# A change to a kernel

A Trainium2 kernel in Tile. Each change is traced through the code before it is run; then its result is given, and at the end why.

## The inputs

From the reference program:

~~~python
kernel_name = 'mk_decoder_preln_d4_seqx_r8_5da453'
~~~

The reference program's inputs, by name, type and shape:

~~~text
x: float32 [32, 128, 128]
ctx_1024: float32 [32, 128, 128]
mask_BxS2_ik0: int32 [32, 128]
mask_BxSxS2_fk0: float32 [32, 128, 128]
L0_attn_in_proj_w: float32 [800, 128]
L0_attn_conv_w: float32 [512, 4]
L0_attn_conv_b: float32 [512]
L0_attn_dt_bias: float32 [32]
L0_attn_A_log: float32 [32]
L0_attn_D_skip: float32 [32]
L0_attn_norm_w: float32 [256]
L0_attn_out_proj_w: float32 [128, 256]
L0_attn_ln_w: float32 [128]
L0_attn_ln_b: float32 [128]
L0_xattn_Wq1: float32 [128, 512]
L0_xattn_Wk1: float32 [128, 512]
L0_xattn_Wv1: float32 [128, 512]
L0_xattn_Wk2: float32 [128, 512]
L0_xattn_Wv2: float32 [128, 512]
L0_xattn_Wo: float32 [512, 128]
L0_xattn_bo: float32 [128]
L0_ffn_gate_w: float32 [16, 128]
L0_ffn_gate_bias: float32 [16]
L0_ffn_Wg: float32 [16, 64, 128]
L0_ffn_Wu: float32 [16, 64, 128]
L0_ffn_Wd: float32 [16, 128, 64]
L0_ffn_Ws_g: float32 [128, 128]
L0_ffn_Ws_u: float32 [128, 128]
L0_ffn_Ws_d: float32 [128, 128]
L1_attn_Wc_down: float32 [128, 64]
L1_attn_Wq_up: float32 [64, 128]
L1_attn_Wkv_up: float32 [64, 16]
L1_attn_Wc_proj: float32 [128, 128]
L1_xattn_Wq: float32 [128, 128]
L1_xattn_bq: float32 [128]
L1_xattn_Wk: float32 [128, 128]
L1_xattn_bk: float32 [128]
L1_xattn_Wv: float32 [128, 128]
L1_xattn_bv: float32 [128]
L1_xattn_Wo: float32 [128, 128]
L1_xattn_bo: float32 [128]
L1_ffn_rw1: float32 [128, 128]
L1_ffn_rb1: float32 [128]
L1_ffn_rw2: float32 [128, 8]
L1_ffn_rb2: float32 [8]
L1_ffn_ew1: float32 [8, 128, 256]
L1_ffn_eb1: float32 [8, 256]
L1_ffn_ew2: float32 [8, 256, 128]
L1_ffn_eb2: float32 [8, 128]
L2_attn_wq: float32 [128, 128]
L2_attn_bq: float32 [128]
L2_attn_wk: float32 [128, 128]
L2_attn_bk: float32 [128]
L2_attn_wv: float32 [128, 128]
L2_attn_bv: float32 [128]
L2_xattn_wq: float32 [128, 128]
L2_xattn_wk: float32 [128, 128]
L2_xattn_wv: float32 [128, 128]
L2_xattn_fc_w: float32 [128, 128]
L2_xattn_fc_b: float32 [128]
L2_xattn_rel_table: float32 [511, 16]
L2_ffn_Wr: float32 [128, 8]
L2_ffn_Wu: float32 [7, 128, 512]
L2_ffn_Wg: float32 [7, 128, 512]
L2_ffn_Wd: float32 [7, 512, 128]
L2_ffn_Wu_s: float32 [128, 512]
L2_ffn_Wg_s: float32 [128, 512]
L2_ffn_Wd_s: float32 [512, 128]
L3_attn_key_param: float32 [1, 32, 128]
L3_attn_Wq: float32 [128, 128]
L3_attn_bq: float32 [128]
L3_attn_Wk: float32 [128, 128]
L3_attn_bk: float32 [128]
L3_attn_Wv: float32 [128, 128]
L3_attn_bv: float32 [128]
L3_attn_Wo: float32 [128, 128]
L3_attn_bo: float32 [128]
L3_xattn_Wout: float32 [128, 128]
L3_xattn_bout: float32 [128]
L3_ffn_weight_q: int8 [128, 128]
L3_ffn_weight_scale: float32 [128]
L3_ffn_bias: float32 [128]
~~~

## The kernel

This version passes the check below. Parts that the changes do not touch are left out, as marked.

~~~python
from contextlib import ExitStack
import numpy as np
import concourse.bacc as bacc
import concourse.bass as bass
import concourse.tile as tile
from concourse import mybir
from concourse.bass_utils import run_bass_kernel_spmd
F32 = mybir.dt.float32
BF16 = mybir.dt.bfloat16
I32 = mybir.dt.int32
I8 = mybir.dt.int8
AF = mybir.ActivationFunctionType
ALU = mybir.AluOpType
AX = mybir.AxisListType
PSUM = bass.MemoryType.PSUM
B, S, D = 32, 128, 128
VALS = 6
CBLS = 4
HALF = B * S // 2
G = 8
J = 4
UNIT = 1536
EPS = 1e-5
NEG = -(2.0**99)
class Columns:
    def __init__(self):
        self.at, self.parts, self.n = {}, [], 0
    def add(self, name, a):
        a = np.asarray(a)
        assert a.ndim == 2 and a.shape[0] <= 128, (name, a.shape)
        self.at[name] = (a.shape[0], self.n, a.shape[1])
        self.parts.append(a)
        self.n += a.shape[1]
    def array(self, rows=128):
        out = np.zeros((rows, self.n), np.float32)
# ... lines 36 to 38 left out
    def view(self, t, name, rows=None):
        r, c, n = self.at[name]
        return t[0 : rows or r, c : c + n]
def constants():
    p = np.arange(128)
    c = Columns()
    c.add("ident", np.eye(128))
    c.add("upper", (p[:, None] <= p[None, :]) * 1.0)
    c.add("ones4", np.broadcast_to(np.repeat(np.eye(4), 8, 1).reshape(1, -1), (128, 128)))
    head = p // 32 * 8 + p % 8
    c.add("spread", (head[:, None] == np.arange(256)[None, :] // 8) * (p[:, None] % 32 // 8 == 1) * 1.0)
    c.add("count", np.broadcast_to(np.arange(40), (128, 40)))
    c.add("row", p[:, None] * 1.0)
    c.add("hm16", (p[:, None] // 8 == np.arange(16)[None, :]) * 1.0)
    c.add("n4", (p[:, None] % 32 // 8 == np.arange(4)[None, :]) * 1.0)
    c.add("m4", (p[:, None] // 32 == np.arange(4)[None, :]) * 1.0)
    k = p % 32
    c.add("means", (p[:, None] // 32 == p[None, :] // 32) * (k[:, None] <= k[None, :]) / (k[None, :] + 1.0))
    c.add("minus", -1.0 * (k[:, None] == 0))
    for e in (4, 8, 16):
# ... lines 59 to 65 stand in the diff
    c.add("causalT", np.where(p[None, :] < p[:, None], NEG, 0.0))
    return c
def split(w):
    n = w.shape[0] // 128
    return w.reshape(n, 128, -1).transpose(1, 0, 2).reshape(128, -1)
def by_slot(w):
    o = np.zeros((w.shape[0], 4, 4, 4, 8), np.float32)
    for n in range(4):
        o[:, n, :, n] = w.reshape(-1, 4, 4, 8)[:, :, n]
    return o.reshape(-1, 512)
def layout(i):
# ... lines 77 to 83 stand in the diff
    first.add("norm_w", split(i["L0_attn_norm_w"][:, None]))
    first.add("D", split(np.repeat(i["L0_attn_D_skip"], 8)[:, None]))
    first.add("flip", np.eye(128)[::-1])
    p, q = np.arange(128), np.arange(64)
    first.add("hm24", (p[:, None] % 8 == np.arange(8)[None, :]) * (p[:, None] % 32 < 24) * 1.0)
# ... lines 89 to 97 stand in the diff
    wide.add("x0_bo", i["L0_xattn_bo"][None])
    rows.add("L3_attn_bv", i["L3_attn_bv"][None])
    for name in ("L2_attn_bv", "L1_ffn_rb2", "L1_xattn_bv", "L1_xattn_bo", "L2_xattn_fc_b", "L3_attn_bo", "L3_xattn_bout"):
        wide.add(name, i[name][None])
    small.add("a1_down", i["L1_attn_Wc_down"])
    small.add("a1_q", i["L1_attn_Wq_up"])
    small.add("a1_k", np.tile(i["L1_attn_Wkv_up"][:, :8], (1, 16)))
# ... lines 105 to 118 left out
    for name in ("L1_xattn_bq", "L2_attn_bq", "L2_attn_bk", "L3_attn_bq", "L3_attn_bk", "L1_ffn_rb1"):
        small.add(name, i[name][:, None])
    small.add("x1_bk", i["L1_xattn_bk"][:, None])
    small.add("f1_eb1", split(i["L1_ffn_eb1"].reshape(-1)[:, None]))
    small.add("f1_eb2", np.tile(i["L1_ffn_eb2"], (3, 1)))
# ... lines 124 to 129 left out
    units = []
    def unit(*parts):
        n = sum(a.shape[1] for a in parts)
        units.append(np.concatenate([*parts, np.zeros((128, UNIT - n), np.float32)], 1))
    unit(i["L0_xattn_Wq1"], i["L0_xattn_Wk1"], i["L0_xattn_Wk2"])
    unit(i["L0_xattn_Wv1"], i["L0_xattn_Wv2"], split(i["L0_xattn_Wo"]))
    unit(i["L0_ffn_Wg"].transpose(2, 0, 1).reshape(128, 1024))
    unit(i["L0_ffn_Wu"].transpose(2, 0, 1).reshape(128, 1024))
    unit(split(i["L0_ffn_Wd"].transpose(0, 2, 1).reshape(1024, 128)))
    up = i["L1_ffn_ew1"].transpose(1, 0, 2).reshape(128, 2048)
    down = split(i["L1_ffn_ew2"].reshape(2048, 128))
    unit(up[:, :1024])
    unit(up[:, 1024:], down[:, :512])
    unit(down[:, 512:])
    shared = (i["L2_ffn_Wu_s"], i["L2_ffn_Wg_s"], split(i["L2_ffn_Wd_s"]))
    unit(*shared)
    experts = [(i["L2_ffn_Wu"][e], i["L2_ffn_Wg"][e], split(i["L2_ffn_Wd"][e])) for e in range(7)] + [shared]
    experts = np.concatenate([np.concatenate(parts, 1) for parts in experts], 0)
    return first, small, wide, rows, np.concatenate(units, 1), experts
class Ordered:
    def __init__(self, tc, engine):
        self.tc, self.engine, self.kept, self.last, self.made = tc, engine, False, None, None
    def keep(self, kept):
        self.kept, self.last = kept, None
    def __getattr__(self, name):
        f = getattr(self.engine, name)
        def call(*args, **kwargs):
            d = self.made = f(*args, **kwargs)
            if self.kept:
                if self.last is not None:
                    info = mybir.DependencyInfo(mybir.DependencyClass.NoSync, mybir.DependencyReason.DATA)
                    self.tc.add_manual_dep(d.ins, self.last.name, info, reason="the order of the program")
                if "dma" not in name:
                    self.last = d.ins
            return d
        return call
def program(ctx, tc, cols, x, ctxt, mask, drop, dfirst, dsmall, dwide, drows, dunits, dexperts, dconst, drel, dwq, out):
    nc = tc.nc
    V, A, T = (Ordered(tc, engine) for engine in (nc.vector, nc.scalar, nc.tensor))
    P, SY = Ordered(tc, nc.gpsimd), nc.sync
    cfirst, csmall, cwide, crows, cconst = cols
    const = ctx.enter_context(tc.tile_pool(name="const", bufs=1))
    units = ctx.enter_context(tc.tile_pool(name="units", bufs=4))
    big = ctx.enter_context(tc.tile_pool(name="big", bufs=1))
    mid = ctx.enter_context(tc.tile_pool(name="mid", bufs=1))
    sm = ctx.enter_context(tc.tile_pool(name="sm", bufs=4))
    dram = ctx.enter_context(tc.tile_pool(name="dram", bufs=1, space=bass.MemoryType.DRAM))
    pp = ctx.enter_context(tc.tile_pool(name="pp", bufs=2, space=PSUM))
    def ps(shape=(128, 512), dtype=F32):
        return pp.tile(list(shape), dtype, tag="ps", name="ps", bufs=2)
# ... lines 180 to 187 left out
    def gmid(shape=(128, 512), dtype=F32):
        return mid.tile(list(shape), dtype, tag="gmid", name="gmid", bufs=10)
    def bmid(shape=(128, 512)):
        return mid.tile(list(shape), F32, tag="bmid", name="bmid", bufs=5)
    def small(*shape):
        n = int(np.prod(shape))
        return sm.tile([128, *shape], F32, tag=f"s{n}", name="s", bufs=4 if n < 128 else 2)
    def follow(*engines):
        for e in (V, A, T, P):
            e.keep(e in engines)
    def mm(o, lhsT, rhs, start=True, stop=True):
        T.matmul(o, lhsT=lhsT, rhs=rhs, start=start, stop=stop)
    def turn_over(o, t):
        T.transpose(o, t, ident)
    def flat(t):
        return t.rearrange("p a b -> p (a b)")
    def bc(ap, axis, n):
        ap = ap.unsqueeze(axis)
        shape = list(ap.shape)
        shape[axis] = n
        return ap.to_broadcast(shape)
    turn = [0]
    def evac(o, p):
        turn[0] ^= 1
        if turn[0]:
            A.copy(o, p)
        else:
            V.tensor_copy(o, p)
# ... lines 216 to 236 stand in the diff
    W = {n: csmall.view(ws, n) for n in csmall.at}
    U = {}
    def load_units(*which):
        for u in which:
            t = units.tile([128, UNIT], F32, tag="unit", name=f"u{u}")
            SY.dma_start(out=t, in_=dunits[:, u * UNIT : (u + 1) * UNIT])
            U[u] = t
    ones1 = K["ones"][0:1, :]
    ones4 = K["ones4"]
    onesb = const.tile([128, 128], BF16, name="onesb")
    V.memset(onesb, 1.0)
    identb = const.tile([128, 128], BF16, name="identb")
# ... lines 249 to 256 stand in the diff
    wq8 = const.tile([128, 32], I32, name="wq8")
    wq = const.tile([128, 128], BF16, name="wq")
    def load_ctx(i):
        t = gmid((128, J, D))
        SY.dma_start(out=t, in_=ctxt[i * J : i * J + J].rearrange("b s d -> s b d"))
        return t
# ... lines 263 to 268 left out
    def norm(src, o, by=None, by2=None):
# ... lines 270 to 279 left out
        P.tensor_tensor(rs, rs, K["nhalf"], ALU.pow)
# ... lines 281 to 284 left out
    def norm_act(src, o):
# ... lines 286 to 291 left out
        P.tensor_tensor(rs, rs, K["nhalf"], ALU.pow)
        yield
        V.scalar_tensor_tensor(sh, mv[:, :, 0], -1.0, rs, ALU.mult, ALU.mult)
        for j in range(J):
            A.activation(o[:, j, :], src[:, j, :], AF.Identity, bias=sh[:, j : j + 1], scale=rs[:, j : j + 1])
        yield
    def layernorm_act(i):
        xn = mid.tile([128, J, D], F32, tag="xn", name="xn", bufs=2)
        steps = norm_act(xg[i], xn)
        next(steps)
        yield
        next(steps)
        xnT = mid.tile([128, 512], F32, tag="xnT", name="xnT", bufs=2)
        transposed(xn, xnT, A.copy)
        yield xnT
    def layernorm(i, xn=None, xnT=None):
        if xn is None:
            xn = mid.tile([128, J, D], F32, tag="xn", name="xn", bufs=2)
            xnT = mid.tile([128, 512], F32, tag="xnT", name="xnT", bufs=2)
        norm(xg[i], xn)
        transposed(xn, xnT, A.copy)
        return xn, xnT
    def normed(i):
        xn = mid.tile([128, J, D], F32, tag="xn", name="xn", bufs=2)
# ... lines 316 to 321 left out
        P.tensor_tensor(rs, rs, K["nhalf"], ALU.pow)
# ... lines 323 to 337 left out
    def first_k_steps(v, e, k, sel, n):
        tile_of = bmid if n * e * e <= 512 else bbig
# ... lines 340 to 365 left out
        tiles = [sm.tile([128, J, 128], BF16, tag="cbl", name="wparts", bufs=CBLS) for _ in range(2)]
# ... lines 367 to 384 left out
    def expand_keys(w, src, bias=None):
# ... lines 386 to 404 left out
        held, probs, turned, outs, ahead = {}, {}, {}, {}, {}
# ... lines 406 to 511 left out
    def attention16_turned(*layers):
        held, shifts, turned, sums, outs, ahead = {}, {}, {}, {}, {}, {}
        groups = len(layers) * G
        last = groups * J
# ... lines 516 to 539 left out
        def probabilities(n):
            g, j = n // J, n % J
            _, scale, _, _, _, extra, bias = layers[g // G]
# ... lines 543 to 614 left out
        def go_round(n, others, then):
            g, j = n // J, n % J
            if n + 2 < last:
# ... lines 618 to 625 left out
            if n >= last - 6:
                next(then, None)
            if n < last:
                weighted(n, 0)
            if n + 1 < last:
                probabilities(n + 1)
            if n < last:
                weighted(n, 1)
            if n + 2 < last:
# ... lines 635 to 638 left out
            next(others, None)
# ... lines 640 to 647 left out
    def linearT(w, src, bias=None, scale=1.0):
        p = ps()
        mm(p, w, src)
        o = gmid()
        if bias is not None:
            A.activation(o, p, AF.Identity, bias=bias, scale=scale)
        else:
            A.mul(o, p, scale)
        return o
    def head_values(src, w, bv):
        p, f = ps((128, J, 128)), bmid((128, J, 128))
        for j in range(J):
            mm(p[:, j], src[:, j * 128 : (j + 1) * 128], w)
        A.copy(f, p)
        tiles = []
        for j in range(J):
            v, fj = values_tile(), f[:, j].rearrange("p (r n e) -> p r n e", r=4, n=4)
            if bv is None:
                P.tensor_copy(diagonal(v), fj)
            else:
                P.tensor_tensor(diagonal(v), fj, bv.rearrange("p (r n e) -> p r n e", r=4, n=4), ALU.add)
            tiles.append(v)
# ... lines 670 to 716 stand in the diff
            p, z, t = ps((128, J, 128)), mid.tile([128, J, 128], F32, tag="val", name="z", bufs=VALS), bmid((128, J, 128))
            mm(flat(p), W0["zd"][:, b * 128 : b * 128 + 128], norms[g])
            A.copy(z, p)
            A.activation(t, z, AF.Tanh, scale=0.5)
            yield
            V.scalar_tensor_tensor(z, t, 1.0, z, ALU.add, ALU.mult)
            zs[g, b] = z
            yield
        def normalize(src, o):
            st, mv, kinds = small(J, 6), small(J, 2), small(4, J)
            rs, sh, more = (kinds[:, k] for k in range(3))
# ... lines 728 to 732 left out
            P.tensor_tensor(rs, rs, K["nhalf"], ALU.pow)
            yield
            V.scalar_tensor_tensor(sh, mv[:, :, 0], -1.0, rs, ALU.mult, ALU.mult)
            V.tensor_scalar(more, rs, 1.0, None, ALU.add)
            yield
            for j in range(J):
                A.activation(o[:, j, :], src[:, j, :], AF.Identity, bias=sh[:, j : j + 1], scale=rs[:, j : j + 1])
            yield
            for j in range(J):
                A.activation(src[:, j, :], src[:, j, :], AF.Identity, bias=sh[:, j : j + 1], scale=more[:, j : j + 1])
        def entry(g):
            xn = mid.tile([128, J, D], F32, tag="xn", name="xn", bufs=2)
            steps = normalize(xg[g], xn)
            for _ in range(3):
                next(steps)
                yield
            norms[g] = transposed(xn, mid.tile([128, 512], F32, tag="xnT", name="xnT", bufs=2), A.copy)
            yield
            next(steps, None)
            P.tensor_tensor(xg[g], xg[g], bc(WW["m_ln_b"], 1, J), ALU.add)
            yield
        def decays(g):
            xnT, side = norms[g], sides[g % 2]
# ... lines 756 to 758 left out
            for j in range(J):
                mm(p[:, j], xnT[:, j * 128 : (j + 1) * 128], W0["zd"][:, 256:288])
            V.tensor_tensor(dt, p, bc(WW["m_dt_bias"], 1, J), ALU.add)
            yield
            A.activation(dt, dt, AF.Tanh, scale=0.5)
            yield
            V.tensor_scalar(dt, dt, 0.0495, 0.0505, ALU.mult, ALU.add)
            V.tensor_tensor(dA, dt, bc(na, 1, J), ALU.mult)
            V.tensor_scalar(dt, dt, 1.0 / 16, None, ALU.mult)
            dA4 = dA.rearrange("p j (r n) -> p j r n", r=4)
            V.tensor_scalar(side[:, :, 0, :, 16:24], dA4, -1.0, None, ALU.mult)
            V.tensor_copy(side[0:64, :, 1, :, 0:8], dA4[0:64])
            V.tensor_copy(side[64:128, :, 1, :, 8:16], dA4[64:128])
            yield
            p = ps((64, J, 32))
            mm(p.rearrange("p j h -> p (j h)"), W0["past64"], dA[0:64].rearrange("p j h -> p (j h)"))
            A.activation(dte[0:64], p, AF.Exp)
# ... lines 776 to 779 left out
        def first(n):
            i, j = n // J, n % J
            side, B, C = sides[i % 2], convs[i, 2], convs[i, 3]
            dt, dte = dts[i]
            xt, xd, xe, right = xts[n % 2], xds[n % 3], xes[n % 3], rights[n % 2]
            p = ps((128, 320))
            left, edge = (side[:, j, k].rearrange("p r c -> p (r c)") for k in range(2))
            mm(p[:, 256:320], edge, W0["fold64"])
            mm(p[:, 128:256], left, W0["upper64"])
# ... lines 789 to 792 left out
            cbl = sm.tile([128, 384], F32, tag="cbl", name="cbl", bufs=CBLS)
            A.copy(cbl[:, 0:320], p)
            A.activation(cbl[:, 320:384], p[:, 256:320], AF.Exp)
            P.tensor_tensor(right, bc(cbl[:, 256:320], 1, 8), bc(W0["hm24"], 2, 64), ALU.mult)
            p = ps((128, 256))
            for c in range(2):
                turn_over(p[:, c * 128 : (c + 1) * 128], convs[i, c][:, j, :])
            A.copy(xt, p)
            P.tensor_tensor(diagonal(xd), xt.rearrange("p (a n e) -> p a n e", a=8, n=4),
# ... lines 802 to 816 stand in the diff
            for h in range(2):
# ... lines 818 to 824 stand in the diff
            if j == 0:
                sums[i] = [acc((128, 2, J, 64)) for _ in range(2)]
                offs[i] = gmid((128, 2, J, 64))
            for b in range(2):
                for k in range(4):
                    for r in range(4):
                        for ch in range(2):
                            rows = slice(64 * ch, 64 * ch + 64)
                            mm(sums[i][ch][32 * r : 32 * r + 32, b, j], flat(xd[rows, 4 * b + r, k]), m[rows, 16 * b + 4 * r + k],
                               k == 0, k == 3)
            p = ps((128, 2, 2, 64))
            for b in range(2):
                mm(p[:, 0, b], xe[:, 128 * b : 128 * b + 128], cbl[0:64, 64:128])
            for b in range(2):
                mm(p[:, 1, b], K["spread"][:, 128 * b : 128 * b + 128], cbl[:, 320:384])
            A.copy(cbl[:, 128:384], p.rearrange("p s b q -> p (s b q)"))
# ... lines 841 to 848 stand in the diff
                    at = slice(64 * ch, 64 * ch + 64)
                    V.scalar_tensor_tensor(y[:, :, at], convs[g, b][:, :, at], W0["D"][:, b : b + 1], sums[g][ch][:, b], ALU.mult, ALU.add)
# ... lines 851 to 871 stand in the diff
                mm(msp[:, j : j + 1], sq[0][:, j], K["ones"][:, 0:1])
            st, mv, rs = small(J, 6), small(J, 2), small(J)
            V.tensor_scalar(rs, msp, EPS / 256, EPS * 1e-5, ALU.mult, ALU.add)
            for j in range(J):
                V.bn_stats(st[:, j, :], ln[:, j, :])
            for j in range(J):
                V.bn_aggr(mv[:, j, :], st[:, j, :])
            V.tensor_tensor(rs, mv[:, :, 1], rs, ALU.add)
            P.tensor_tensor(rs, rs, K["nhalf"], ALU.pow)
            yield
            for j in range(J):
                V.scalar_tensor_tensor(ln[:, j, :], ln[:, j, :], rs[:, j : j + 1], WW["m_ln_w"], ALU.mult, ALU.mult)
            V.tensor_tensor(xg[g], xg[g], ln, ALU.add)
            yield
        def go(what, g, *more):
            if 0 <= g < G:
                key = what, g, *more
                if key not in late:
# ... lines 890 to 943 stand in the diff
            elif j == 2:
# ... lines 945 to 959 stand in the diff
            if 0 <= n + 1 < G * J:
                weighted(n + 1, 0)
            if 0 <= n < G * J:
                third(n)
# ... lines 964 to 985 stand in the diff
        next(lead)
        go(joined, G - 1)
        next(lead)
        go(joined, G - 1)
        follow()
        return late[joined, G - 1]
    def layer1():
        ua, ub = U[0], U[1]
        ctxs, normal, sources, keys, queries, values, probs, outs, heads = ({} for _ in range(9))
        def prepare(i, step):
# ... lines 996 to 998 left out
            else:
                transposed(ctxs.pop(i), ctxT[i], A.copy)
                sources[i] = turned_over(normal.pop(i))
                P.tensor_tensor(xg[i], xg[i], bc(WW["x0_bo"], 1, J), ALU.add)
        def project_in(n):
# ... lines 1004 to 1007 left out
            q, k = gmid((128, 4, 128)), keys[n // 2][:, n % 2]
            for w, src, o, copy in ((0, sources[i], q, A.copy), (1, sources[i], k[:, :, 0:128], V.tensor_copy),
                                    (2, ctxT[i], k[:, :, 128:256], A.copy)):
# ... lines 1011 to 1013 left out
                copy(o, p)
# ... lines 1015 to 1022 left out
        def scores(n, c2):
# ... lines 1024 to 1033 left out
            V.tensor_reduce(m, s.rearrange("p h c k -> p (h c) k"), AX.X, ALU.max)
            V.tensor_scalar(m, m, -0.125, None, ALU.mult)
            def exponentials():
                for half in range(2):
                    for k in range(2):
                        h = 4 * c2 + 2 * k + half
                        A.activation(pr[:, h, :], s[:, half, k, :], AF.Exp, bias=m[:, 2 * half + k : 2 * half + k + 1], scale=0.125,
# ... lines 1041 to 1077 left out
        last = G * J
# ... lines 1079 to 1138 left out
    def layer2():
# ... lines 1140 to 1187 left out
        def group(i, cwT, pick, then):
            xnT = heads.pop(i)[0]
            oT = acc()
            def up(c):
                block = slice(c * 128, (c + 1) * 128)
# ... lines 1193 to 1205 left out
            for c in range(9):
                block = slice(c * 128, (c + 1) * 128)
# ... lines 1208 to 1213 left out
                if c > 1 and i + 1 == G:
                    next(then, None)
# ... lines 1216 to 1220 left out
    def layer3():
        pasts = []
        for name in ("causal", "causalT"):
            rows, past = gmid((128, 4, 128)), sm.tile([128, 4, 128], BF16, tag="cbl", name="past", bufs=CBLS)
            _, at, n = cconst.at[name]
            for r in range(4):
                SY.dma_start(out=rows[32 * r : 32 * r + 32], in_=dconst[:, at : at + n].rearrange("(a p) k -> p a k", p=32))
            V.tensor_copy(past, rows)
            pasts.append(past)
        def corners(past, r):
            at = slice(32 * r, 32 * r + 32)
            return [(slice(32 * a, 32 * a + 32), identb[at, at], bc(past[at, a], 1, 4)) for a in range(4)]
        def before(i, h):
# ... lines 1234 to 1238 left out
            mm(p[0:64, :], W["a1_down"], xnT)
            lat = gmid((64, 512))
            A.copy(lat, p[0:64, :])
            def late():
                h["kT"] = linearT(W["a1_k"], lat)
                h["q"] = linearT(W["a1_q"], lat)
                h["k"], h["qx"] = gbig((128, 4, 512)), bbig((128, 4, 512))
                for n in range(4):
                    P.tensor_scalar(h["k"][:, n, :], h["kT"], K["n4"][:, n : n + 1], None, ALU.mult)
# ... lines 1248 to 1252 left out
            for n in range(4):
                V.tensor_scalar(h["qx"][:, n, :], h["q"], K["n4"][:, n : n + 1], None, ALU.mult)
# ... lines 1255 to 1257 left out
            for j in range(J):
                mm(pv[:, j, :], lat[:, j * 128 : (j + 1) * 128], W["a1_v"])
            A.copy(f, pv)
            P.tensor_copy(diagonal(v)[:, 0:J], bc(f, 2, 4))
            h["v"] = lambda j, r, n: flat(v[:, j, n])
        return before, 8**-0.5, lambda i, j, r: corners(pasts[0], r), W["a1_o"], None, lambda r: corners(pasts[1], r), None
    def layer4():
        masks = {}
        mi32, mb32 = small(128).bitcast(I32)[0:B], small(64).bitcast(BF16)[0:B]
        SY.dma_start(out=mi32, in_=mask)
        V.tensor_scalar(mb32, mi32, 0.0, -1e20, ALU.is_equal, ALU.mult)
# ... lines 1269 to 1276 stand in the diff
            yield
            mb = masks[i] = gmid((128, J * S), BF16)
            V.tensor_scalar(mb, mi, 0.0, -1e20, ALU.is_equal, ALU.mult)
            xnT = turned_over(xn)
            yield
            h["k"] = expand_keys(W["x1_Wk"], ctxT[i], W["x1_bk"])
            yield
            h["q"] = linearT(W["x1_Wq"], xnT, W["L1_xattn_bq"], 8**-0.5)
            yield
            h["v"] = head_values(ctxT[i], W["x1_Wv"], WW["L1_xattn_bv"])
# ... lines 1287 to 1289 left out
        return before, 1.0, extra, W["x1_Wo"], WW["L1_xattn_bo"], None, lambda i, j: hidden[:, i * J + j : i * J + j + 1]
    def layer5():
        heads = {}
        def front(i):
# ... lines 1294 to 1296 left out
            else:
                xn = mid.tile([128, J, D], F32, tag="xn", name="xn", bufs=2)
# ... lines 1299 to 1304 left out
            mm(p, W["f1_rw1"], xnT)
            hT = gmid()
            if i == 0:
                t = bmid()
                A.activation(hT, p, AF.Identity, bias=W["L1_ffn_rb1"])
                A.activation(t, hT, AF.Tanh, scale=0.5)
                yield
                V.scalar_tensor_tensor(hT, t, 1.0, hT, ALU.add, ALU.mult)
            else:
                A.activation(hT, p, AF.Silu, bias=W["L1_ffn_rb1"])
            lg = ps((128, J, 8))
            for j in range(J):
                mm(lg[:, j, :], hT[:, j * 128 : (j + 1) * 128], W["f1_rw2"])
            l, m = small(J, 8), small(J)
            V.scalar_tensor_tensor(l, lg, 1.0 if i else 0.5, bc(WW["L1_ffn_rb2"], 1, J), ALU.mult, ALU.add)
            yield
            sel = first_k(l, 8, 2)
            V.tensor_reduce(m, l, AX.X, ALU.max)
            V.tensor_tensor(l, l, bc(m, 2, 8), ALU.subtract)
            A.activation(l, l, AF.Exp)
            V.tensor_tensor(sel, sel, l, ALU.mult)
            V.tensor_reduce(m, sel, AX.X, ALU.add)
# ... lines 1327 to 1331 left out
        def setup():
            pick = picks(8)
            eb2 = W["f1_eb2"]
# ... lines 1335 to 1441 left out
        SY.dma_start(out=rel, in_=bass.AP(drel.tensor, 0, [[1, 128], [255, 16], [1, 128]]))
# ... lines 1443 to 1452 left out
    def layer8(side):
        N = G // 2
        TOKENS = (256, 128)[side]
        TILES = (HALF + 7 * (TOKENS - 1)) // TOKENS
        E = D + 1
        xs = dram.tile([TILES * TOKENS + HALF, E], F32, name=f"xs{side}", tag=f"xs{side}")
        ys = dram.tile([HALF + TILES * TOKENS, D], F32, name=f"ys{side}", tag=f"ys{side}")
        xs_rows = xs[0 : TILES * TOKENS].rearrange("(p n) e -> p n e", p=128)
        rows = TILES * TOKENS // 128
# ... lines 1462 to 1479 left out
        xnTs, sums, ins, mids, norms, blocks, got = {}, {}, {}, {}, {}, {}, {}
# ... lines 1481 to 1492 left out
            P.tensor_tensor(rs, rs, K["nhalf"], ALU.pow)
# ... lines 1494 to 1531 left out
        def place():
# ... lines 1533 to 1551 left out
            first = small(8)
# ... lines 1553 to 1579 left out
        def shared_up(i, c):
            block = slice(c * 128, (c + 1) * 128)
# ... lines 1582 to 1605 left out
            w = units.tile([128, UNIT], F32, tag="unit", name="we")
# ... lines 1607 to 1611 left out
            xt = sm.tile([128, half, E], F32, tag="cbl", name="xt", bufs=CBLS)
            SY.dma_start(out=xt, in_=xs[t * TOKENS : t * TOKENS + TOKENS].rearrange("(a p) e -> p a e", p=128))
            at = sm.tile([128, half], I32, tag="at", name="at", bufs=8)
            P.tensor_copy(at, xt[:, :, D].bitcast(I32))
            ins[t] = ins[t], xt, at
        def up(t):
# ... lines 1618 to 1624 left out
            for c2 in range(2):
                pa = two((128, 2, 2, TOKENS))
                for part in range(2):
                    for c in range(2):
                        block = slice(part * 512 + (2 * c2 + c) * 128, part * 512 + (2 * c2 + c) * 128 + 128)
# ... lines 1630 to 1657 left out
        def pieces():
            xTs, pas, hs, ps_x, ps_y, ats = {}, {}, {}, {}, {}, {}
            def early(k):
# ... lines 1661 to 1725 left out
            def weights():
                shared8[side] = units.tile([128, UNIT], F32, tag="unit", name="u8")
                SY.dma_start(out=shared8[side], in_=dunits[:, 8 * UNIT : 9 * UNIT])
# ... lines 1729 to 1766 left out
        ready, gate, route, place, send, shared, load, rows, up, down, collect, TILES, _ = layer8(0)
# ... lines 1768 to 1833 left out
        beside.append([lambda i=i: collect(i) for i in range(N)])
        beside.extend(pieces())
    def layer9():
# ... lines 1837 to 1850 left out
        zs, ordered = {}, {}
# ... lines 1852 to 1948 left out
        first, rest, later = beside
        total = len(rest)
        done = {}
        def one_more(between=()):
            early, late = rest.pop(0)
# ... lines 1954 to 1968 left out
        def go(key):
            f, i = key
            if key not in done:
                done[key] = f(i)
            next(done[key], None)
# ... lines 1974 to 1985 left out
        for slot, (i, n, todo) in enumerate(schedule):
# ... lines 1987 to 2013 left out
    def layer10(i):
        E = P if i < G - 1 else V
        c, dm = load_ctx(i), gmid((128, J, D))
        SY.dma_start(out=dm, in_=drop[i * J : i * J + J].rearrange("b q k -> q b k"))
# ... lines 2018 to 2034 left out
        for half in range(2):
            for j in (2 * half, 2 * half + 1):
                A.activation(pr[:, j], s[:, j], AF.Exp, bias=m[:, j : j + 1], scale=1.0 / 32, accum_out=den[:, j : j + 1])
# ... lines 2038 to 2041 left out
        prT = bmid()
        transposed(pr, prT, A.copy)
# ... lines 2044 to 2048 left out
        yT = gmid()
        A.copy(yT, o)
        yield
        p = ps((128, J, 128))
        for j in range(J):
            mm(p[:, j, :], yT[:, j * 128 : (j + 1) * 128], W["x3_W"])
# ... lines 2055 to 2057 left out
    def layer11(i):
        rnd = 1.5 * 2.0**23
        E = P if i < G - 1 else V
        xn = mid.tile([128, J, D], F32, tag="xn", name="xn", bufs=2)
        steps = norm_act(xg[i], xn)
        next(steps)
        yield
        next(steps)
        P.tensor_tensor(xg[i], xg[i], bc(WW["qbias"], 1, J), ALU.add)
        yield
        am, inv = small(J), small(J)
        V.tensor_reduce(am, xn, AX.X, ALU.max, apply_absolute_value=True)
# ... lines 2070 to 2072 left out
        q = bmid((128, J, D))
# ... lines 2074 to 2078 left out
        for j in range(J):
            T.transpose(t[:, j * 128 : (j + 1) * 128], q[:, j, :], ident)
        qT = gmid((128, 512), BF16)
# ... lines 2082 to 2084 left out
        o = bmid((128, J, D))
        for j in range(J):
            mm(p[:, j, :], qT[:, j * 128 : (j + 1) * 128], wq)
        yield
        for j in range(J):
            V.scalar_tensor_tensor(o[:, j, :], p[:, j, :], am[:, j : j + 1], WW["qscale"], ALU.mult, ALU.mult)
# ... lines 2091 to 2101 stand in the diff
    lead3, run3 = attention16_turned(layer3(), layer4())
    run2(lead3)
    lead5, run5, last6 = layer5()
    run3(iter(()), lead5)
    load_units(8)
    bias7, layer = layer7()
# ... lines 2108 to 2112 left out
def kernel(**inputs):
    i = {k: np.asarray(v) for k, v in inputs.items()}
    first, small, wide, rows, units, experts = layout(i)
    const = constants()
    arrays = {
# ... lines 2118 to 2121 left out
        "first": first.array(),
        "small": small.array(),
        "wide": wide.array(1),
        "rows": rows.array(1),
        "units": units,
        "experts": experts,
        "const": const.array(),
        "rel": i["L2_xattn_rel_table"][128:383].T,
        "wq": np.ascontiguousarray(i["L3_ffn_weight_q"].T).view(np.int32),
# ... lines 2131 to 2133 left out
    for name, a in arrays.items():
        a = np.ascontiguousarray(a)
        sent[f"in_{name}"] = a
        args.append(nc.dram_tensor(f"in_{name}", a.shape, mybir.dt.from_np(a.dtype), kind="ExternalInput").ap())
    args.append(nc.dram_tensor("out", (B, S, D), F32, kind="ExternalOutput").ap())
    with tile.TileContext(nc) as tc, ExitStack() as ctx:
        program(ctx, tc, (first, small, wide, rows, const), *args)
    r = run_bass_kernel_spmd(nc, [sent], core_ids=[0])
    return r.results[0]["out"]
~~~

## The check

Each version is built for the chip and then run in the instruction-level simulator with its race detector on. The run must end, and the outputs must be finite and agree with the reference within bounds. A version can fail by a data race, a semaphore race, a deadlock, NaN or inf, wrong values, a read of memory that it has not written, or a refusal by the build. The simulator fills memory that was never written with NaN and refuses most reads of bytes that still belong to an earlier tile. Tile gives a tile its slot at its first write; tiles of one tag take their slots in the order in which the code first writes them, while other ready work may be reordered; a deadlock over slots is found when the kernel is built.

## Change 1, to the kernel above

~~~diff
--- before.py
+++ after.py
@@ -59,7 +59,6 @@
         i = np.arange(e)
         c.add(f"tri{e}", np.broadcast_to(((i[None, :] < i[:, None]) * 1.0).reshape(1, -1), (128, e * e)))
     c.add("ones", np.ones((128, 128)))
-    c.add("nhalf", np.full((128, 4), -0.5))
     c.add("pick16", (p[:, None] % 16 == 4 * (p[:, None] // 32) + np.arange(4)[None, :]) * 1.0)
     c.kept = c.n
     c.add("causal", np.where(p[None, :] > p[:, None], NEG, 0.0))
@@ -77,7 +76,7 @@
     first, small, rows, wide = Columns(), Columns(), Columns(), Columns()
     w = i["L0_attn_in_proj_w"].T
     first.add("zd", np.concatenate([w[:, :256], w[:, 768:]], 1))
-    first.add("xbc", w[:, 256:768])
+    first.add("xbc", split(i["L0_attn_in_proj_w"][256:768]))
     first.add("out", split(i["L0_attn_out_proj_w"].T))
     first.add("cw", split(i["L0_attn_conv_w"]))
     first.add("cb", split(i["L0_attn_conv_b"][:, None]))
@@ -89,9 +88,10 @@
     first.add("upper64", (p[:, None] <= p[None, :]) * (p[:, None] // 64 == p[None, :] // 64) * 1.0)
     first.add("fold64", (p[:, None] % 64 <= q[None, :]) * 1.0)
     first.add("past64", (q[:, None] > q[None, :]) * 1.0)
-    first.add("acausal", np.where(q[None, :] < p[:, None] % 64, NEG, 0.0))
+    first.add("seen", (q[None, :] >= p[:, None] % 64) * 1.0)
     for name in ("A_log", "dt_bias", "ln_w", "ln_b"):
         wide.add("m_" + name, i["L0_attn_" + name][None])
+    wide.early = wide.n
     wide.add("gate_bias", i["L0_ffn_gate_bias"][None])
     wide.add("qscale", i["L3_ffn_weight_scale"][None])
     wide.add("qbias", i["L3_ffn_bias"][None])
@@ -216,21 +216,26 @@
     cs = const.tile([128, cconst.kept], F32, name="cs")
     K = {n: cconst.view(cs, n) for n in cconst.at if cconst.at[n][1] < cconst.kept}
     ident = K["ident"]
+    K["nhalf"] = const.tile([128, 4], F32, name="nhalf")
+    P.memset(K["nhalf"], -0.5)
     xg = []
     for i in range(G):
         t = const.tile([128, J, D], F32, name=f"x{i}")
         SY.dma_start(out=t, in_=x[i * J : i * J + J].rearrange("b s d -> s b d"))
         xg.append(t)
         if i == 0:
-            SY.dma_start(out=cs, in_=dconst[:, 0 : cconst.kept])
+            SY.dma_start(out=ident, in_=dconst[:, 0:128])
+            SY.dma_start(out=cs[:, 128:], in_=dconst[:, 128 : cconst.kept])
             w0 = units.tile([128, cfirst.n], F32, tag="unit", name="w0")
             A.dma_start(out=w0, in_=dfirst)
             ww = const.tile([128, cwide.n], F32, name="ww")
-            A.dma_start(out=ww, in_=dwide.to_broadcast([128, cwide.n]))
-            wr = const.tile([1, crows.n], F32, name="wr")
-            A.dma_start(out=wr, in_=drows)
+            A.dma_start(out=ww[:, 0 : cwide.early], in_=dwide[:, 0 : cwide.early].to_broadcast([128, cwide.early]))
+    taps = units.tile([128, UNIT], F32, tag="unit", name="taps")
+    SY.dma_start(out=ww[:, cwide.early :], in_=dwide[:, cwide.early :].to_broadcast([128, cwide.n - cwide.early]))
+    wr = const.tile([1, crows.n], F32, name="wr")
+    SY.dma_start(out=wr, in_=drows)
     ws = const.tile([128, csmall.n], F32, name="ws")
-    A.dma_start(out=ws, in_=dsmall)
+    SY.dma_start(out=ws, in_=dsmall)
     W0 = {n: cfirst.view(w0, n) for n in cfirst.at}
     WW = {n: cwide.view(ww, n, 128) for n in cwide.at}
     WR = {n: crows.view(wr, n) for n in crows.at}
@@ -249,8 +254,6 @@
     V.tensor_copy(identb, ident)
     pick16 = const.tile([128, 4], BF16, name="pick16")
     V.tensor_copy(pick16, K["pick16"])
-    acausal = const.tile([128, 64], BF16, name="acausal")
-    V.tensor_copy(acausal, W0["acausal"])
     flip = const.tile([128, 128], BF16, name="flip")
     V.tensor_copy(flip, W0["flip"])
     ctxT = [const.tile([128, 512], F32, name=f"ctxT{i}") for i in range(G)]
@@ -670,47 +673,53 @@
         return lambda j, r, n: flat(tiles[j][:, r, n])
     def layer0(lead):
         na = const.tile([128, 32], F32, name="na")
-        A.activation(na, WW["m_A_log"], AF.Exp)
-        V.tensor_scalar(na, na, -1.0, None, ALU.mult)
-        for b in range(2):
-            mean, block = small(1), W0["out"][:, b * 128 : b * 128 + 128]
-            V.tensor_scalar(block, block, W0["norm_w"][:, b : b + 1], None, ALU.mult)
-            V.tensor_reduce(mean, block, AX.X, ALU.add)
-            V.tensor_scalar(mean, mean, -1.0 / 128, None, ALU.mult)
-            V.tensor_scalar(block, block, mean[:, 0:1], None, ALU.add)
-        V.tensor_scalar(W0["D"], W0["D"], 0.25, None, ALU.mult)
+        def weights():
+            A.activation(na, WW["m_A_log"], AF.Exp)
+            V.tensor_scalar(na, na, -1.0, None, ALU.mult)
+            yield
+            for b in range(2):
+                mean, block = small(1), W0["out"][:, b * 128 : b * 128 + 128]
+                V.tensor_scalar(block, block, W0["norm_w"][:, b : b + 1], None, ALU.mult)
+                V.tensor_reduce(mean, block, AX.X, ALU.add)
+                V.tensor_scalar(mean, mean, -1.0 / 128, None, ALU.mult)
+                V.tensor_scalar(block, block, mean[:, 0:1], None, ALU.add)
+            V.tensor_scalar(W0["D"], W0["D"], 0.25, None, ALU.mult)
+            yield
+        def tap(c, k):
+            return W0["xbc"][:, c * 128 : c * 128 + 128] if k == 3 else taps[:, c * 384 + k * 128 : c * 384 + k * 128 + 128]
+        def make_taps(c):
+            d, p = bmid((128, 4, 128)), ps((128, 4, 128))
+            V.tensor_tensor(d, bc(ident, 1, 4), bc(W0["cw"][:, 4 * c : 4 * c + 4], 2, 128), ALU.mult)
+            mm(flat(p), W0["xbc"][:, c * 128 : c * 128 + 128], flat(d))
+            A.copy(taps[:, c * 384 : c * 384 + 384], p[:, 0:3].rearrange("p k c -> p (k c)"))
+            V.tensor_copy(tap(c, 3), p[:, 3])
         kept = [gbig((128, 2, 1024)) for _ in range(3)]
         more = bbig()
-        for t in (*kept[0:2], more):
-            P.memset(t, 0.0)
-        sides = []
-        for n in range(2):
-            t = kept[0][:, n].rearrange("p (j s r c) -> p j s r c", j=J, s=2, r=4)
-            for token, side, at in ((0, 0, 0), (64, 0, 8), (0, 1, 16)):
-                one = bc(bc(ident[:, token : token + 1], 1, J), 2, 4)
-                P.tensor_copy(t[:, :, side, :, at : at + 8], one.to_broadcast([128, J, 4, 8]))
-            sides.append(t)
+        sides = [kept[0][:, n].rearrange("p (j s r c) -> p j s r c", j=J, s=2, r=4) for n in range(2)]
+        def fill():
+            for t in (*kept[0:2], more):
+                P.memset(t, 0.0)
+            for t in sides:
+                for token, side, at in ((0, 0, 0), (64, 0, 8), (0, 1, 16)):
+                    one = bc(bc(ident[:, token : token + 1], 1, J), 2, 4)
+                    P.tensor_copy(t[:, :, side, :, at : at + 8], one.to_broadcast([128, J, 4, 8]))
         xds = [t.rearrange("p (a n m e) -> p a n m e", a=8, n=4, m=4) for t in (kept[1][:, 0], kept[1][:, 1], more[:, 0:1024])]
         rights = [kept[2][:, n, 0:512].rearrange("p (a k) -> p a k", a=8) for n in range(2)]
         xts = [kept[2][:, n, 512:768] for n in range(2)]
         xes = [t[0:64] for t in (kept[2][:, 0, 768:1024], kept[2][:, 1, 768:1024], more[:, 1024:1280])]
         norms, zs, convs, dts, fronts, mids, sums, offs, outs, late = {}, {}, {}, {}, {}, {}, {}, {}, {}, {}
         def conv(g, c):
-            p, x = ps((128, J, 128)), bmid((128, J, 128))
-            mm(flat(p), W0["xbc"][:, c * 128 : (c + 1) * 128], norms[g])
-            A.copy(x, p)
-            yield
-            o = gmid((128, J, 128))
-            w = W0["cw"][:, 4 * c : 4 * c + 4]
-            A.activation(o, x, AF.Identity, bias=W0["cb"][:, c : c + 1], scale=w[:, 3:4])
-            yield
-            for k in range(2, -1, -1):
+            p, o = ps((128, J, 128)), gmid((128, J, 128))
+            x = norms[g].rearrange("p (j s) -> p j s", j=J)
+            for k in range(3, -1, -1):
                 d = 3 - k
-                V.scalar_tensor_tensor(o[:, :, d:], x[:, :, 0 : 128 - d], w[:, k : k + 1], o[:, :, d:], ALU.mult, ALU.add)
-            yield
-            A.activation(x, o, AF.Tanh, scale=0.5)
-            yield
-            V.scalar_tensor_tensor(o, x, 1.0, o, ALU.add, ALU.mult)
+                mm(p[:, :, d:], tap(c, k), x[:, :, 0 : 128 - d], k == 3, k == 0)
+            A.activation(o, p, AF.Identity, bias=W0["cb"][:, c : c + 1])
+            yield
+            t = bmid((128, J, 128))
+            A.activation(t, o, AF.Tanh, scale=0.5)
+            yield
+            V.scalar_tensor_tensor(o, t, 1.0, o, ALU.add, ALU.mult)
             convs[g, c] = o
             yield
         def gate(g, b):
@@ -802,15 +811,14 @@
                             bc(dt[:, j, :].rearrange("p (a n) -> p a n", a=8), 3, 8), ALU.mult)
             P.tensor_tensor(xe.rearrange("p (h e) -> p h e", e=8), xt[0:64].rearrange("p (h e) -> p h e", e=8),
                             bc(dte[0:64, j, :], 2, 8), ALU.mult)
+            P.tensor_tensor(cbl[:, 0:64], cbl[:, 0:64], W0["seen"], ALU.mult)
             fronts[n] = xd, xe, cbl, right
         def second(n):
             _, _, cbl, right = fronts[n]
             segs = [two((128, 2, 8, 64)) for _ in range(2)]
             for r in range(4):
-                mm(segs[r // 2][:, r % 2], identb, bc(acausal, 1, 8), True, False)
-            for r in range(4):
                 rows = slice(32 * r, 32 * r + 24)
-                mm(segs[r // 2][:, r % 2], cbl[rows, 128:256], right[rows], False, True)
+                mm(segs[r // 2][:, r % 2], cbl[rows, 128:256], right[rows])
             mids[n] = bbig((128, 2, 16, 64)), segs
         def exponentials(n):
             m, segs = mids[n]
@@ -818,7 +826,7 @@
                 A.activation(m[:, h], segs[h].rearrange("p r a q -> p (r a) q"), AF.Exp)
         def weighted(n, h):
             m = mids[n][0]
-            V.tensor_tensor(m[:, h], m[:, h], bc(fronts[n][2][:, 0:64], 1, 16), ALU.mult)
+            V.scalar_tensor_tensor(m[:, h], m[:, h], 1.0, bc(fronts[n][2][:, 0:64], 1, 16), ALU.min, ALU.mult)
         def third(n):
             i, j = n // J, n % J
             (xd, xe, cbl, _), m = fronts.pop(n), mids.pop(n)[0].rearrange("p s h q -> p (s h) q")
@@ -841,8 +849,8 @@
             both = cbl[:, 128:384].rearrange("p (s b q) -> p s b q", s=2, b=2)
             V.tensor_tensor(offs[i][:, :, j], both[:, 0], both[:, 1], ALU.mult)
         def joined(g):
-            ys, sq = [], []
-            tile_of = gmid if g == G - 1 else bmid
+            last, ys, sq = g == G - 1, [], []
+            tile_of = gmid if last else bmid
             for b in range(2):
                 y = tile_of((128, J, 128))
                 for ch in (1, 0):
@@ -851,21 +859,25 @@
                 ys.append(y)
             for b, y in enumerate(ys):
                 V.tensor_tensor(y[:, :, 64:128], y[:, :, 64:128], offs[g][:, b], ALU.add)
-                V.tensor_tensor(y, y, zs.pop((g, b)), ALU.mult)
-            yield
-            for y in ys:
+            if not last:
+                yield
+            for b, y in enumerate(ys):
+                z = zs[g, b]
+                V.tensor_tensor(z, y, z, ALU.mult)
+            yield
+            for b in range(2):
                 q = tile_of((128, J, 128))
-                A.activation(q, y, AF.Square)
+                A.activation(q, zs[g, b], AF.Square)
                 sq.append(q)
             P.tensor_tensor(sq[0], sq[0], sq[1], ALU.add)
             yield
             op = ps((128, J, 128))
             for j in range(J):
                 for b in range(2):
-                    mm(op[:, j], ys[b][:, j], W0["out"][:, b * 128 : b * 128 + 128], b == 0, b == 1)
+                    mm(op[:, j], zs[g, b][:, j], W0["out"][:, b * 128 : b * 128 + 128], b == 0, b == 1)
             ln = tile_of((128, J, 128))
             A.copy(ln, op)
-            if g < G - 1:
+            if not last:
                 yield
             msp = ps((128, J))
             for j in range(J):
@@ -890,54 +902,56 @@
                     late[key] = what(g, *more)
                 next(late[key], None)
         follow(T, A, V)
+        P.keep(True)
+        prepared = weights()
         go(entry, 0)
         go(entry, 0)
         go(entry, 0)
-        go(entry, 1)
+        fill()
+        make_taps(2)
         go(entry, 0)
+        make_taps(3)
+        next(prepared)
+        go(conv, 0, 2)
         go(decays, 0)
+        make_taps(0)
+        go(conv, 0, 3)
         go(conv, 0, 2)
         go(entry, 1)
+        make_taps(1)
         go(decays, 0)
-        go(conv, 0, 2)
+        go(conv, 0, 0)
         go(conv, 0, 3)
         go(conv, 0, 2)
+        go(decays, 0)
+        go(conv, 0, 1)
+        go(conv, 0, 0)
         go(conv, 0, 3)
         go(entry, 1)
-        go(conv, 0, 2)
-        go(conv, 0, 3)
-        go(conv, 0, 0)
-        go(conv, 0, 2)
-        go(conv, 0, 0)
         go(decays, 0)
-        go(conv, 0, 3)
+        go(conv, 0, 1)
         go(conv, 0, 0)
         go(entry, 1)
-        go(conv, 0, 3)
-        go(entry, 0)
-        go(decays, 0)
-        go(conv, 0, 1)
-        go(conv, 0, 1)
-        go(conv, 0, 0)
         go(conv, 0, 1)
         go(decays, 0)
-        go(conv, 0, 0)
-        go(conv, 0, 1)
-        go(conv, 0, 1)
         go(entry, 1)
+        next(prepared)
+        go(entry, 0)
+        P.keep(False)
         for n in range(-2, G * J):
             i, j = n // J, n % J
             convs_now = [(1, 2)] if n == -2 else [(1, 3), (1, 0)] if n == -1 else [(i + 1, 1) if j == 0 else (i + 2, (2, 3, 0)[j - 1])]
             def go_conv():
                 for g, c in convs_now:
                     go(conv, g, c)
+            if j == 0:
+                go(joined, i - 1)
             go_conv()
             if 0 <= n + 2 < G * J:
                 first(n + 2)
             go_conv()
             if j == 0:
                 go(decays, i + 1)
-                go(joined, i - 1)
                 go(gate, i, 0)
             elif j == 1:
                 go(joined, i - 1)
@@ -945,15 +959,17 @@
                 go(decays, i + 2)
                 go(decays, i + 2)
                 go(entry, i + 3)
+                go(joined, i - 1)
             elif j == 3:
                 go(gate, i + 1, 1)
                 go(entry, i + 3)
+                go(joined, i - 1)
             if 0 <= n + 1 < G * J:
                 second(n + 1)
             go_conv()
             if 0 <= n + 1 < G * J:
                 exponentials(n + 1)
-            if j == 0:
+            if j == 1:
                 go(joined, i - 1)
             elif j == 3:
                 go(entry, i + 3)
@@ -964,22 +980,18 @@
             if 0 <= n + 1 < G * J:
                 weighted(n + 1, 1)
             if j == 0:
-                go(joined, i - 1)
                 go(entry, i + 2)
-                go_conv()
             elif j == 1:
-                go_conv()
-                go(joined, i - 1)
                 go(entry, i + 2)
             elif j == 2:
                 go(decays, i + 2)
                 go(gate, i + 1, 1)
-                go_conv()
             elif j == 3:
                 go(gate, i + 1, 0)
-                go_conv()
                 go(decays, i + 2)
-            go_conv()
+                go(joined, i - 1)
+            if n == -1:
+                go(entry, 1)
             if n >= G * J - 5:
                 next(lead)
         go(joined, G - 1)
@@ -1269,8 +1281,9 @@
         p, hidden = ps((128, B)), const.tile([128, B], F32, name="hidden")
         mm(p, mb32, identb[0:B, 0:B])
         V.tensor_copy(hidden, p)
-        V.tensor_scalar(W["L1_xattn_bq"], W["L1_xattn_bq"], 8**-0.5, None, ALU.mult)
         def before(i, h):
+            if i == 0:
+                V.tensor_scalar(W["L1_xattn_bq"], W["L1_xattn_bq"], 8**-0.5, None, ALU.mult)
             mi = gmid((128, J * S), I32)
             SY.dma_start(out=mi, in_=mask[i * J : i * J + J].rearrange("b s -> (b s)").unsqueeze(0).to_broadcast([128, J * S]))
             xn = normed(i)
@@ -2091,11 +2104,11 @@
         V.tensor_tensor(xg[i], xg[i], o, ALU.add)
         SY.dma_start(out=out[i * J : i * J + J].rearrange("b s d -> s b d"), in_=xg[i])
         yield
-    load_units(0, 1, 2, 3, 4)
+    load_units(0, 1)
     SY.dma_start(out=wq8, in_=dwq)
     lead1, run1 = layer1()
     rest0 = layer0(lead1)
-    load_units(5)
+    load_units(2, 3, 4, 5)
     lead2, run2 = layer2()
     run1(rest0, lead2)
     load_units(6, 7)
~~~

### Trace

1. The diff in order.
   - constants(): drops "nhalf".
   - layout(): repacks "xbc" as `split(...)`, swaps "acausal" for "seen", adds `wide.early`.
   - program() head: `K["nhalf"]` becomes a memset tile. The cs and ww loads are split in two. A `taps` tile is added in tag "unit" (bufs=4). The acausal tile is removed.
   - layer0: weight preparation becomes a generator. `make_taps` and `fill` are added. conv becomes four accumulating matmuls.
   - first/second/weighted: the mask moves from PSUM to `cbl[:, 0:64]`, and `ALU.min` is added.
   - joined: the gated product is written into the z tiles (tag "val"), and step counts change.
   - Prologue and loop schedule are reordered, and P is kept in order in the prologue.
   - layer4: the scaling of bq moves into before(0). Unit loads become (0,1) then (2,3,4,5).

2. Do the split loads cover every byte? "ident" is the first column block, so `out=ident` covers columns 0 to 127 and `cs[:, 128:]` covers the rest. In `wide`, only the four "m_" rows are added before `wide.early = wide.n`. ww is written in [0, early) by A and [early, n) by SY, both before any reader in the code. `K["nhalf"]` is [128,4], written by P.memset before its first pow, and matches `rs` of small(J). Closed.

3. Is the tap algebra right? xbc block c now holds [channel p, input d]. `d` is ident[p,q]*cw[p,k], shape (128,4,128). The matmul gives out[d, k, q] = W[q,d]*cw[q,k]. As lhsT this gives output channel q, summed over input d. Taps k=0..2 go to c*384..c*384+384, and for c=3 that ends at 1536 = UNIT. Tap 3 overwrites the xbc block after the matmul has read it; Tile orders this write after that read. The old form was w3*x + cb plus shifts with d = 3-k, and the new one is the same sum. Closed.

4. Is the PSUM group legal? p is 4*128*4 = 2048 bytes, one bank. k=3 has d=0 and start=True, covering all columns. k=2,1,0 accumulate on 4*127, 4*126 and 4*125 columns, which are subsets already written. Columns 0 to 2 of each j never meet the matmul carrying stop. The PSUM page of the Trainium skill says last_mm has no observable effect, so the values stand.

5. Unit slots. The write order is w0 (DMA), u0, u1, then taps at the first `A.copy(taps...)` inside layer0, since layer0 has no yield of its own and runs when called. That is four tiles in four slots. u2 and u3 come after layer0. w0's last printed reader is the `W0["out"]` matmul in the third call of joined(G-1), still inside layer0. The last reader of taps is conv(7,1). u4 and u5 wait for u0 and u1, as u4 and u5 did before. `ua, ub = U[0], U[1]` exist when layer1() is called. No cycle.

6. Generator counts. conv has 3 steps. In the prologue conv(0,2), (0,3), (0,0) and (0,1) get 3 calls each, each after its own make_taps. The loop has three go_conv calls, also 3. entry(1) gets 4 calls in the prologue and a fifth at n=-1. entry(2) gets n=-2 one, n=-1 two, n=0 one, n=1 one: 5. decays(0) gets 5 calls. `next(prepared)` runs twice with two yields, so no StopIteration. na is written before decays step 3, and fill precedes the side copies.

7. joined(g) for g<7 now has 6 steps. Calls are j=0 one, j=1 two, j=2 one, j=3 two: 6. The last group has 4 steps; three calls plus the returned generator still match. Its third call does op, ln, msp and pow.

8. Does a held xnT (bufs=2) block? xnT of entry(2) is written at the end of n=0. norms[0] readers are the prologue convs, decays(0), gate(0,1) at n=-2 and gate(0,0) at n=-1, all earlier in code. entry(4) writes at n=8; norms[2] is last read by gate(2,0) at n=7 (conv(2,1) at n=4). Closed.

9. gmid, bufs=10. V, A and T each follow program order, so a write asking for an eleventh tile before a release would be a cycle if that release depends on the write or on work ordered behind it.
   - Start of n=4i, live: group i-1 has convs 0,1 and offs (3), group i has 4, group i+1 has 3. Total 10.
   - `go(joined, i-1)` now comes before go_conv. Its first step reads both convs and offs, dropping to 7. conv(i+1,1) gives 8, offs[i] gives 9.
   - n=4i+1: conv(i+2,2) makes 10. first(4i+3) then frees B and C: 8. The next two convs make 9 and 10.
   
   It fits exactly; at n=1 the count is also 10.

10. bmid, bufs=5. At j=0: gate t 1, y 2, conv t 1, total 4. At j=1 the y tiles go before q0 and q1. At j=2: q0, conv t, ln, total 3. At j=3: q0, ln, gate t, conv t, total 4. make_taps frees d at once. Closed.

11. val, bufs=6. z(g) now lives until the joined matmul at j=2. Live then: z(g) 2 and z(g+1) 2, with gate(g+2,1) written later in that trip. Five would be fine. At the tail the z tiles of groups 6 and 7 are held longer while `next(lead)` runs. The lead's use of "val" is in lines left out, so this stays open as a small deadlock risk.

12. Mask. "seen" is 1 where q >= p%64, exactly where acausal was 0. P multiplies `cbl[:, 0:64]` after A.copy wrote it, and V reads it in weighted; Tile sees both. P touches SBUF only. Each segs matmul now stands alone with start=True and covers its own bank (8*64 fp32 = 2 KiB). The four row tiles no longer accumulate after an identity matmul, and r=0 and r=1 write different banks.

13. Can the unmasked exponent break values? Acausal entries are positive, and exp may be large. dt is at most 0.1, so over 64 tokens the sum is at most 6.4*exp(A_log), which overflows only for exp(A_log) above about 14. `ALU.min` with 1.0 turns even inf into 1 before the multiply by 0, so no NaN arises. Causal entries are at most 1, so min leaves them alone. An inf in the intermediate tile would depend on unseen inputs.

14. joined: `V.tensor_tensor(z, y, z, mult)` is elementwise in place with identical access patterns. Squares and the out matmul read zs, the same product ys held. The `W0["out"]` and D scaling run at the second `next(prepared)`, before the loop. In layer4, bq is scaled once at i == 0, ahead of `h["q"]`. Closed.

15. Weighing. No certain fault is found. The riskiest new accesses are the gmid writes at exactly 10 live tiles, closed by `if j == 0: go(joined, i - 1)` standing before go_conv. Behind them are the tail use of "val" and an inf in exp before the clamp, both only possible. The forecast is a pass.

Verdict before the run: it passes the check (chance of passing: 77 in 100).

### Result

The version passed the check.

## Why change 1 passed

A near version deadlocked:

~~~text
DeadlockException: Deadlock detected!
Tile u3_130 (needed by I-131, InstDMACopy from kernel.py::247) is waiting for a slot of tag 'unit' of pool 'units' (bufs=4); all of that tag's slots are held by u0_124, u1_126, u2_128, w0_82.
If the tiles on a line above must be live at the same time, raise bufs= for their tag or give some of them another tag.
  line 2152, in kernel: with tile.TileContext(nc) as tc, ExitStack() as ctx:
~~~

From that version to this one:

~~~diff
--- before.py
+++ after.py
@@ -2105,9 +2105,9 @@
         SY.dma_start(out=out[i * J : i * J + J].rearrange("b s d -> s b d"), in_=xg[i])
         yield
-    load_units(0, 1, 2, 3, 4)
+    load_units(0, 1)
     SY.dma_start(out=wq8, in_=dwq)
     lead1, run1 = layer1()
     rest0 = layer0(lead1)
-    load_units(5)
+    load_units(2, 3, 4, 5)
     lead2, run2 = layer2()
     run1(rest0, lead2)
~~~

The change puts one more tile into tag 'unit' (bufs=4): `taps`, first written by `A.copy(taps...)` in `make_taps`, inside `layer0(lead1)`. With `load_units(0, 1)` before it, the first writes are w0, u0, u1, taps: exactly four. u2 to u5 are first written after layer0's code, so their waits can end: layer0's last use of w0 needs no later unit.

The near version calls `load_units(0, 1, 2, 3, 4)` first. w0, u0, u1 and u2 fill the tag, as its message lists, and u3 and u4 stand ahead of taps in the order of first writes. u3 waits for a slot. w0 is held until `W0["out"]` is read in `joined(G - 1)`, which depends on convolutions that read taps. Taps cannot pass u3. u0, u1 and u2 are likely kept by later layers' work, which comes no earlier than the end of layer0.

The deciding rule, from the check's text, is that tiles of one tag are first written in code order; the message confirms the four holders. The kernel before the change kept the five early loads safely because it had no taps: w0 could be released by layer0 without another unit slot.

On a chip. No chip run of this version is shown, and a pass in the simulator leaves that open.

The trace in hindsight. The forecast was right. Step 5 decided it: it placed w0, u0, u1 and taps in the four slots, put u2 and u3 after layer0, and found w0's last printed reader inside layer0. It did not work out that the old five early loads would deadlock, and step 15 ranked the gmid tiles as riskiest instead. The recounted figures hold: 10 gmid tiles at the peak, 6 calls of joined for earlier groups, 3 of each convolution, and taps ending at 1536. The pass settles step 11's doubt about the tail use of "val", which rested on left-out lines, and shows that step 13's possible inf caused no failure on the tested inputs.

To carry over. When a change adds a long-lived tile to a full tag, list that tag's first writes in code order and check that no tile queued ahead of the new one waits for a slot whose release depends on the new one.
